# A change to a kernel

A Trainium2 kernel in raw Bass. Each change is traced through the code before it is run; then its result is given, and at the end why.

## The inputs

The reference program's inputs, by name, type and shape:

~~~text
x: float32 [8, 256, 512]
ctx_2048: float32 [8, 256, 512]
L0_attn_qkv_w: float32 [1536, 512]
L0_attn_qkv_b: float32 [1536]
L0_attn_gate_w: float32 [512, 512]
L0_attn_gate_b: float32 [512]
L0_attn_proj_w: float32 [512, 512]
L0_attn_proj_b: float32 [512]
L0_attn_norm_w: float32 [512]
L0_xattn_Wq: float32 [1024, 512]
L0_xattn_Wk: float32 [512, 128]
L0_xattn_Wv: float32 [512, 128]
L0_xattn_Wsk: float32 [512, 128]
L0_xattn_Wsv: float32 [512, 128]
L0_xattn_Wo: float32 [512, 512]
L0_ffn_base_w: float32 [512, 512]
L0_ffn_base_b: float32 [512]
L0_ffn_router_w: float32 [8, 512]
L0_ffn_router_b: float32 [8]
L0_ffn_lora_A: float32 [8, 512, 16]
L0_ffn_lora_B: float32 [8, 16, 512]
~~~

## The kernel

This version passes the check below. Parts that the changes do not touch are left out, as marked.

~~~python
from contextlib import ExitStack
import numpy as np
import concourse.bass as bass
from concourse import mybir
F32 = mybir.dt.float32
BF16 = mybir.dt.bfloat16
ALU = mybir.AluOpType
ACT = mybir.ActivationFunctionType
AX = mybir.AxisListType
P = 128
S = 32
NB, N, C = 8, 256, 512
T = N // P
KT = C // P
HA, DA = 16, 32
HT = P // DA
TOK = P // HA
GRP = P // TOK
# ... lines 19 to 25 left out
EARLY, LATE = 6, 4 + 2 + KVB + KT
BIG = -1.0e30
MAGIC = 12582912.0
EPS_RMS, EPS_LN = 1e-6, 1e-5
def constants():
    f = {}
# ... lines 32 to 58 stand in the diff
    b["rep"] = rep
    q, k = np.arange(S)[:, None], np.arange(S)[None, :]
    m = np.zeros((P, 2, 2, S))
    m[:S, 0] = np.where(k > q, 0.0, BIG)[:, None]
    m[:S, 1] = np.where(k <= q, 0.0, BIG)[:, None]
    b["mask_nat"] = m.reshape(P, -1)
    key = np.zeros((P, 2, 2, S))
    for r in range(2 * S):
        key[r, r // S, :, r % S] = 1
    b["key"] = key.reshape(P, -1)
    r = np.arange(2 * S)[:, None, None, None]
    qq = (np.arange(4)[:, None, None] * S + np.arange(S)[None, None, :])[None]
    ok = np.broadcast_to((qq - r >= 0) & (qq - r < WIN), (2 * S, 4, G, S))
    m = np.zeros((P, 4 * P))
    m[:2 * S] = np.where(ok, 0.0, BIG).reshape(2 * S, -1)
    b["mask_tr"] = m
    slope = (np.power(np.float32(2.0), (-8.0 * np.arange(HB, dtype=np.float32) / HB)) * np.float32(DB ** 0.5)).astype(np.float32)
    trunc = lambda v: (v.astype(np.float32).view(np.uint32) & 0xFFFF0000).view(np.float32)
    s1 = trunc(slope); s2 = trunc(slope - s1); s3 = slope - s1 - s2
    qx = np.zeros((HB, S)); qx[:, 3], qx[:, 4], qx[:, 5] = s1, s2, s3
    b["qx"] = np.broadcast_to(qx[None], (P, HB, S)).reshape(P, -1)
    kx = np.zeros((P, T, S)); kx[:, :, 0:3] = 1
    for t in range(T):
        kx[:, t, 3:6] = (np.arange(P) + P * t - N // 2)[:, None]
    b["kx"] = kx.reshape(P, -1)
    def pack(d):
# ... lines 85 to 87 left out
        return at, np.concatenate(list(d.values()), axis=1).astype(np.float32)
    return pack(f), pack(b)
def program(nc, d, out):
    (f_at, f_arr), (b_at, b_arr) = constants()
    ctx = ExitStack()
    with ctx:
        def sb(name, shape, dt=F32):
            return ctx.enter_context(nc.sbuf_tensor(name, shape, dt))
        class Signal:
            def __init__(self, name, per):
                self.sem = ctx.enter_context(nc.semaphore(name))
                self.per = per
            def upto(self, b, k=None):
                return self.per * b + (self.per if k is None else k)
            def __call__(self, eng, b, k=None):
                eng.wait_ge(self.sem, self.upto(b, k))
            def before(self, eng, b):
                if not (isinstance(b, int) and b == 0):
                    eng.wait_ge(self.sem, self.per * b)
        class Chain:
# ... lines 108 to 112 left out
            def link(self, ins):
                self.k += 1
                ins.then_inc(self.s.sem, 1)
                self.eng.wait_ge(self.s.sem, self.s.per * self.b + self.k)
            def end(self):
                assert self.k == self.s.per, (self.k, self.s.per)
        cf = sb("cf", [P, f_arr.shape[1]])
# ... lines 120 to 128 stand in the diff
        kx = bc("kx").rearrange("p (t c) -> p t c", t=T)
        qkv_sign = sb("qkv_sign", [P, KT, 3 * C], BF16)
        proj_sign = sb("proj_sign", [P, KT, C], BF16)
        base_t = sb("base_t", [P, KT, C])
        wq = sb("wq", [P, 2 * KT, C])
        wkv = sb("wkv", [P, 4, KT, P])
# ... lines 135 to 145 left out
        x_res = sb("x_res", [P, T, C])
        xq = sb("xq", [P, T, C], BF16)
        xq_t = sb("xq_t", [P, KT, N], BF16)
        st_a = sb("st_a", [P, 8, T])
        nat = sb("nat", [P, T, 3, C])
# ... lines 151 to 162 stand in the diff
        rinv_a = sb("rinv_a", [P, HA])
        out_a = sb("out_a", [P, T, C])
        q8 = out_a[:, :, :].rearrange("p t (n h) -> p t n h", h=HA)
        stats = sb("stats", [P, T, 6])
        mv_a = sb("mv_a", [P, T, 2])
# ... lines 168 to 201 left out
        ps = ctx.enter_context(nc.psum_tensor("ps", [P, 8, 512], F32))
        bank = lambda k: ps[:, k, :]
        bankb = lambda k: ps[:, k, :].bitcast(BF16)
# ... lines 205 to 227 left out
        xq_here = Signal("xq_here", 1)
        qkv_full = Signal("qkv_full", 6)
        nat_here = Signal("nat_here", 6)
        t8_here = Signal("t8_here", 6)
        vt_turn = Signal("vt_turn", 2)
# ... lines 233 to 239 stand in the diff
        s_max = Signal("s_max", 4)
        m_parts = Signal("m_parts", 2)
        m_turn = Signal("m_turn", 2)
        m_here = Signal("m_here", 2)
        st_full = Signal("st_full", 8)
        pa_here = Signal("pa_here", 8)
        oa_full = Signal("oa_full", 2)
        rec_full = Signal("rec_full", 1)
        outa_here = Signal("outa_here", 2)
# ... lines 249 to 313 left out
        def carried(eng, n):
            eng.sem_inc(carry[n], 1)
        ch = {n: Chain("ch_" + n, k) for n, k in dict(a1=2, a2=12, a3=4, a4=3, b1=4, b2=3, b3=2, b4=3, c1=15, c2=3).items()}
# ... lines 317 to 321 left out
        NEXT, A, B, C_ = -1, 0, 1, 2
# ... lines 323 to 336 left out
        def _(sp):
# ... lines 338 to 345 left out
            raw_load(1)
            sp.dma_start(cf[:, :], d["const_f"]).then_inc(const_in.sem, 16)
            early = [
                (qkv_bias[:, :], row(d["L0_attn_qkv_b"]).to_broadcast([P, 3 * C])),
                (proj_bias[:, :], row(d["L0_attn_proj_b"]).to_broadcast([P, C])),
# ... lines 351 to 357 stand in the diff
                if n == 1:
                    raw_load(2)
                sp.dma_start(dst, src).then_inc(w_in.sem, 16)
            raw_load(3)
            def late():
                raw_load(4)
                sp.dma_start(router_nat[:, :], d["L0_ffn_router_w"]).then_inc(rout_in.sem, 16)
                loads = [(wkv[:, n, :, :], d["L0_xattn_" + w].rearrange("(k p) n -> p k n", p=P))
                         for n, w in enumerate(("Wsk", "Wk", "Wsv", "Wv"))]
# ... lines 367 to 377 left out
            def a0(b):
                x_kept.before(sp, b)
                x_scaled.before(sp, b)
                a_max.before(sp, b)
                sp.dma_start(x_in[:, :, :], one(xv, b)).then_inc(x_here.sem, 16)
            def b1(b):
                ob_turn.before(sp, b)
                sp.dma_start(c_in[:, :, :], one(cv, b)).then_inc(c_here.sem, 16)
            def b2(b):
# ... lines 387 to 396 left out
            run(sp, [(NEXT, a0), (B, b2), (C_, c2), (A, b1)], late)
# ... lines 398 to 400 left out
        def _(pool):
# ... lines 402 to 408 left out
            def a0(b):
                a_max(pool, b)
                x_here(pool, b)
                x_round.before(pool, b)
                o_round.before(pool, b)
                carried(pool, "pool")
                for t in range(T):
                    ins = pool.tensor_scalar(y_a[:, t, :], x_in[:, t, :], st_a[:, 1, t:t + 1], 127.0, ALU.mult, ALU.mult)
                ins.then_inc(x_scaled.sem, 1)
            def a1(b):
                za_here.before(pool, b)
# ... lines 420 to 435 stand in the diff
                b_max(pool, b)
                x_round(pool, b)
                carried(pool, "pool")
                for t in range(T):
                    ins = pool.tensor_scalar(y_a[:, t, :], out_a[:, t, :], st_a[:, 5, t:t + 1], 127.0, ALU.mult, ALU.mult)
                ins.then_inc(o_scaled.sem, 1)
            def a4(b):
                va_here(pool, b)
                pool.tensor_tensor(rs_a[:, 3, :], rs_a[:, 2, :], neghalf, ALU.pow).then_inc(ra_here.sem, 1)
            def b4(b):
                vb_here(pool, b)
                pool.tensor_tensor(rs_b[:, 1, :], rs_b[:, 0, :], neghalf, ALU.pow).then_inc(rb_here.sem, 1)
            def c1(b):
                x2_turn(pool, b)
                for t in range(T):
                    ins = pool.tensor_tensor(z_c[:, t, :], x2[:, t, :], base_bias[:, :], ALU.add)
                ins.then_inc(x2_kept.sem, 1)
            def c2(b):
                vc_here(pool, b)
                pool.tensor_tensor(rs_c[:, 1, :], rs_c[:, 0, :], neghalf, ALU.pow).then_inc(rc_here.sem, 1)
            run(pool, [(A, a1), (C_, c1), (A, a3), (NEXT, a0), (C_, c2), (A, a4), (B, b4)])
        @block.scalar
        def _(act):
            act.dma_start(cb[:, 0:P], d["const_b"][:, 0:P]).then_inc(eye_in.sem, 16)
            act.dma_start(cb[:, P:], d["const_b"][:, P:]).then_inc(const_in.sem, 16)
# ... lines 461 to 465 left out
            for n in range(3):
                act.wait_ge(turned.sem, n + 1)
                act.activation(qkv_sign[:, :, n * C:(n + 1) * C].rearrange("p k (j o) -> p k j o", j=4),
                               ps[:, 2 * n:2 * n + 2, :].bitcast(BF16).rearrange("p b (k j o) -> p (b k) j o", k=2, j=4),
                               ACT.Copy).then_inc(kept.sem, 1)
            act.wait_ge(turned.sem, 4)
            act.activation(proj_sign[:, :, :].rearrange("p k (j o) -> p k j o", j=4),
                           ps[:, 6:8, :].bitcast(BF16).rearrange("p b (k j o) -> p (b k) j o", k=2, j=4),
                           ACT.Copy).then_inc(kept.sem, 1)
            def late():
                act.wait_ge(turned.sem, 5)
                act.activation(rl[:, :, 0:E], ps[:, 4, 0:KT * E].rearrange("p (k e) -> p k e", e=E), ACT.Copy).then_inc(kept.sem, 1)
                act.wait_ge(turned.sem, 6)
                act.activation(base_t[:, :, :], ps[:, 4:8, :], ACT.Copy).then_inc(kept.sem, 1)
            def a1(b):
                xq_turn(act, b)
                pr_full.before(act, b)
                act.activation(xq_t[:, :, :].rearrange("p k (t n) -> p t k n", t=T),
                               bankb(0).rearrange("p (t k n) -> p t k n", t=T, k=KT), ACT.Copy).then_inc(xq_here.sem, 1)
            def a1_q(b):
                qt_turn(act, b)
                act.activation(q_t[:, :, :], bank(1).rearrange("p (k n) -> p k n", k=KT), ACT.Copy).then_inc(qt_here.sem, 1)
            def a1_v(b):
                vt_turn(act, b)
                for t in range(T):
                    act.activation(v8t[t].rearrange("p (c a) d -> p a c d", a=HT),
# ... lines 492 to 504 stand in the diff
                act.activation(nat[:, t, 0, :], out_a[:, t, :], ACT.Square,
                               accum_out=st_a[:, 3, t:t + 1]).then_inc(sq_here.sem, 1)
            def a3_t(b):
                oq_turn(act, b)
                act.activation(xq_t[:, :, :].rearrange("p k (t n) -> p t k n", t=T),
                               bankb(0).rearrange("p (t k n) -> p t k n", t=T, k=KT), ACT.Copy).then_inc(oq_here.sem, 1)
            def b1_x1(b):
                for t in range(T):
                    x1_turn(act, b, t + 1)
                    act.activation(x1_t[:, :, t * P:(t + 1) * P], bank(6 + t).rearrange("p (k n) -> p k n", k=KT),
                                   ACT.Copy).then_inc(x1t_here.sem, 1)
            def b1_c(b):
                for t in range(T):
                    c_turn(act, b, t + 1)
                    act.activation(c_t[:, :, t * P:(t + 1) * P], bank(4 + t).rearrange("p (k n) -> p k n", k=KT),
                                   ACT.Copy).then_inc(ct_here.sem, 1)
            def b1_k(b, t):
# ... lines 522 to 524 left out
                else:
                    qb_turn.before(act, b)
                act.activation(kn[:, :, :, 0:DB], bank(4)[:, 0:2 * P].rearrange("p (s g d) -> p s g d", s=2, g=KVB),
                               ACT.Copy).then_inc(q_first.sem, 1)
            def b1_q(b, t):
# ... lines 530 to 532 left out
                act.activation(qn[:, :, 0:DB], bank(5).rearrange("p (h d) -> p h d", d=DB),
                               ACT.Copy).then_inc(q_first.sem, 1)
            def b1_keep(b, t):
                for n in range(4):
                    qb_turn(act, b, 6 * t + 2 + n + 1)
                    act.activation(qt_b[:, 4 * t:4 * t + 4, 2 * n:2 * n + 2, :].rearrange("p i g q -> p g i q"),
                                   bankb(6 + n % 2).rearrange("p (g i q) -> p g i q", g=2, i=4),
                                   ACT.Copy).then_inc(qb_act.sem, 1)
            def b2(b):
                mb_turn(act, b)
                act.activation(maxt_b[:, :, :], bankb(4)[0:3 * S, 0:2 * P].rearrange("p (a q) -> p a q", a=2),
                               ACT.Copy).then_inc(mb_here.sem, 1)
# ... lines 545 to 554 left out
            def b3_keep(b, r):
# ... lines 556 to 558 left out
                act.activation(o_tb[:, :, :], ps[:, 6:8, :].rearrange("p b (i n) -> p (b i) n", i=4),
                               ACT.Copy).then_inc(ob_here.sem, 1)
            def b4(b):
                of_turn(act, b)
                act.activation(o_fb[:, :, :].rearrange("p h (i q) -> p i h q", q=S),
                               ps[:, 6:8, :].rearrange("p b (i h q) -> p (b i) h q", h=G, q=S), ACT.Copy).then_inc(of_here.sem, 1)
            def c1_x2(b):
                for t in range(T):
                    x2_turn(act, b, t + 1)
                    act.activation(x2_t[:, :, t * P:(t + 1) * P], bank(6 + t).rearrange("p (k n) -> p k n", k=KT),
                                   ACT.Copy).then_inc(x2t_here.sem, 1)
# ... lines 570 to 572 left out
            def c2(b):
                gm_turn(act, b)
                act.activation(gm_t[:, :, :], bank(0)[:, 0:2 * P].rearrange("p (t n) -> p t n", t=T), ACT.Copy).then_inc(gmt_here.sem, 1)
            of = lambda f, n: lambda b: f(b, n)
            of = lambda f, *n: lambda b: f(b, *n)
            exps = lambda m: [(B, of(b3, m, 0)), (B, of(b3, m, 1))]
            run(act, [(B, b1_c), (C_, c1_x2), (B, b1_x1), (C_, c1), (A, a1_q), (B, of(b1_k, 0)), (B, of(b1_q, 0)),
                      (A, a1_v), (B, of(b1_k, 1)), (B, of(b1_keep, 0)), (B, of(b1_q, 1)), (B, of(b1_keep, 1)),
                      (A, of(a2_m, 0)), (A, of(a2_x, 0, range(4))), (A, of(a3_sq, 0)), (A, of(a2_m, 1)), (A, of(a2_x, 1, range(3))),
                      (B, b2), (A, of(a2_x, 1, [3]))] + exps(0) + [(A, of(a3_sq, 1)), (C_, c2)] + exps(1) + exps(2) + exps(3) + [(A, a3_t)]
                + [(B, of(b3, 4, 0)), (B, of(b3_keep, 0)), (B, of(b3, 4, 1))] + exps(5) + exps(6) + exps(7)
                + [(B, of(b3_keep, 1)), (NEXT, a1), (B, b4)], late)
        @block.tensor
        def _(pe):
            pe.wait_ge(eye_in.sem, 16)
            for n in range(4):
                pe.wait_ge(signed.sem, n + 1)
                for k in range(KT):
                    for j in range(4):
                        mm = pe.transpose(bankb(2 * n + k // 2)[:, (k % 2) * C + j * P:(k % 2) * C + (j + 1) * P],
                                          sgn[n % 2][:, j, k * P:(k + 1) * P], eyeb)
# ... lines 594 to 597 left out
            pe.matmul(bank(3)[:, 0:4], ones, abs_sums[:, :], start=True, stop=True).then_inc(total.sem, 1)
# ... lines 599 to 602 left out
            def late():
                pe.wait_ge(rout_in.sem, 16)
                for k in range(KT):
                    mm = pe.transpose(bank(4)[:, k * E:(k + 1) * E], router_nat[0:E, k * P:(k + 1) * P], eye[0:E, 0:E])
# ... lines 607 to 609 left out
                for k in range(KT):
                    for j in range(4):
                        mm = pe.transpose(bank(4 + k)[:, j * P:(j + 1) * P], raw[0][:, j, k * P:(k + 1) * P], eye)
# ... lines 613 to 615 left out
            def a1(b):
# ... lines 617 to 619 left out
                for t in range(T):
                    for k in range(KT):
                        mm = pe.transpose(bankb(0)[:, t * C + k * P:t * C + (k + 1) * P], xq[:, t, k * P:(k + 1) * P], eyeb)
                mm.then_inc(xq_turn.sem, 1)
            def a1_qkv(b, t, which=range(3)):
                if t == 0 and 0 in which:
                    xq_here(pe, b)
                    za_here.before(pe, b)
# ... lines 628 to 634 left out
            def a1_state(b):
                nat_here(pe, b, 4)
                for k in range(KT):
                    mm = pe.transpose(bank(1)[:, k * P:(k + 1) * P], nat[:, 1, 0, k * P:(k + 1) * P], eye)
# ... lines 639 to 644 left out
            def a1_v(b, t):
# ... lines 646 to 650 left out
                t8_here(pe, b, 3 * t + 3)
                carried(pe, "pe")
                for j in range(GRP):
                    c, a = j // HT, j % HT
                    mm = pe.transpose(bank(a)[:, (t * 4 + c) * DA:(t * 4 + c + 1) * DA],
                                      v8[a * S:(a + 1) * S, c * TOK:(c + 1) * TOK, :].rearrange("p n h -> p (n h)"),
# ... lines 657 to 696 stand in the diff
                        for f in range(KT):
                            mm = pe.matmul(bank(2)[:, f * P:(f + 1) * P], q_t[:, f, :], kv_bd[:, f, :], start=True, stop=True)
                        mm.then_inc(rec_full.sem, 1)
            def a3_t(b):
                o_round(pe, b)
                for t in range(T):
                    for k in range(KT):
                        mm = pe.transpose(bankb(0)[:, t * C + k * P:t * C + (k + 1) * P], xq[:, t, k * P:(k + 1) * P], eyeb)
# ... lines 705 to 713 left out
            def b1_x1(b):
                x2t_here.before(pe, b)
                for t in range(T):
                    x1_here(pe, b, t + 1)
                    for k in range(KT):
                        mm = pe.transpose(bank(6 + t)[:, k * P:(k + 1) * P], x1[:, t, k * P:(k + 1) * P], eye)
                    mm.then_inc(x1_turn.sem, 1)
            def b1_c(b):
                c_here(pe, b)
                zb_here.before(pe, b)
                for t in range(T):
                    for k in range(KT):
                        mm = pe.transpose(bank(4 + t)[:, k * P:(k + 1) * P], c_in[:, t, k * P:(k + 1) * P], eye)
# ... lines 727 to 756 left out
            def b1_kt(b, t):
# ... lines 758 to 760 left out
                for half in range(2):
                    if t:
                        qb_act(pe, b, 3 + half)
                    for g in range(4):
                        for src in range(2):
                            o = bankb(6 + half)[:, g * C // 2:(g + 1) * C // 2].rearrange("p (c s k) -> p c s k", s=2, k=S)[:, :, src, :]
                            mm = pe.transpose(o, kn[:, src, 4 * half + g, :], eyeb)
                    mm.then_inc(qb_turn.sem, 1)
            def b1_qt(b, t, quarters):
                q_slots(pe, b, 2 * t + 2)
                for q in quarters:
# ... lines 772 to 775 left out
                    for g in range(2):
                        for hh in range(G):
                            o = bankb(6 + q % 2)[:, g * C:(g + 1) * C].rearrange("p (i h q) -> p i h q", i=4, h=G)[:, :, hh, :]
                            mm = pe.transpose(o, qn[:, (2 * q + g) * G + hh, :], eyeb)
                    mm.then_inc(qb_turn.sem, 1)
            def b2(b, i):
# ... lines 782 to 798 left out
            def b2_max(b):
                mb_parts(pe, b)
                for a in range(2):
                    mm = pe.transpose(bankb(4)[0:3 * S, a * P:(a + 1) * P], maxp_b[:, a, :, :, :].rearrange("p a i g -> p (a i g)"), eyeb)
                mm.then_inc(mb_turn.sem, 1)
            def b3_s(b, m, half):
# ... lines 805 to 828 left out
            def b3_back(b, r):
                ob_here(pe, b, r + 1)
                for i in range(QB):
                    k = 4 * r + i // 4 if r else 3 * (i // 4)
                    mm = pe.transpose(bank(k)[:, (i % 4) * P:(i % 4 + 1) * P], o_tb[:, i, :], eye)
                mm.then_inc(ob_turn.sem, 1)
            def b4_on(b):
                on_here(pe, b)
                for i in range(QB):
                    mm = pe.transpose(bank(6 + i // 4)[:, (i % 4) * P:(i % 4 + 1) * P], on_b[:, i, :, :].rearrange("p g d -> p (g d)"), eye)
# ... lines 839 to 844 left out
            def c1_x2(b):
                for t in range(T):
                    x2_here(pe, b, t + 1)
                    for k in range(KT):
                        mm = pe.transpose(bank(6 + t)[:, k * P:(k + 1) * P], x2[:, t, k * P:(k + 1) * P], eye)
# ... lines 850 to 856 left out
            def c2_gates(b):
                zc_here.before(pe, b)
                if isinstance(b, int) and b + 2 >= NB:
                    za_here(pe, NB - 1)
                else:
                    outa_here(pe, b + 2)
                gm_here(pe, b)
                for t in range(T):
                    mm = pe.transpose(bank(0)[:, t * P:(t + 1) * P], gm[:, t, :], eye)
# ... lines 866 to 873 left out
            of = lambda f, n: lambda b: f(b, n)
            of = lambda f, *n: lambda b: f(b, *n)
            def attend(m, *between):
                return [(B, of(b3_s, m, 0)), (B, of(b3_w, m - 1)), (B, of(b3_s, m, 1)), *between]
            run(pe, [(B, b1_c), (A, of(a1_qkv, 1)), (C_, c1_x2), (B, b1_x1), (C_, c1), (B, b1_v),
# ... lines 879 to 892 stand in the diff
                + [(B, of(b3_w, 7)), (NEXT, a1), (B, of(b3_back, 1)), (NEXT, of(a1_qkv, 0, [0])), (B, b4_on),
                   (NEXT, of(a1_qkv, 0, [1])), (B, of(b4, 0)), (B, of(b4, 1)), (NEXT, of(a1_qkv, 0, [2]))], late)
        @block.vector
        def _(dve):
            for n in range(4):
# ... lines 898 to 907 left out
            link0(dve.tensor_scalar(wscale[:, 0:1], wscale[:, 2:3], 1.0 / (3 * C * C), 1e-5, ALU.mult, ALU.max))
            link0(dve.tensor_scalar(wscale[:, 1:2], wscale[:, 3:4], 1.0 / (C * C), 1e-5, ALU.mult, ALU.max))
            link0(dve.tensor_scalar(wscale[:, 0:2], wscale[:, 0:2], 1.0 / 127.0, None, ALU.mult))
# ... lines 911 to 913 left out
            def a0(b):
# ... lines 915 to 918 left out
                c.link(dve.tensor_scalar(st_a[:, 0, :], st_a[:, 7, :], 1e-5, None, ALU.max))
                dve.reciprocal(st_a[:, 1, :], st_a[:, 0, :]).then_inc(a_max.sem, 1)
                c.link(dve.tensor_scalar(st_a[:, 2, :], st_a[:, 0, :], wscale[:, 0:1], None, ALU.mult))
                c.end()
            def a0_round(b):
                x_scaled(dve, b)
                oq_turn.before(dve, b)
                dve.tensor_scalar(xq[:, :, :], y_a[:, :, :], MAGIC, MAGIC, ALU.add, ALU.subtract).then_inc(x_round.sem, 1)
            def a1_nat(b, t, which=range(3)):
                for w in which:
                    qkv_full(dve, b, 3 * t + w + 1)
                    dve.scalar_tensor_tensor(nat[:, t, w, :], bank(1 + w), st_a[:, 2, t:t + 1], qkv_bias[:, w * C:(w + 1) * C],
                                             ALU.mult, ALU.add).then_inc(nat_here.sem, 1)
            def a1_t8(b, t, which):
                if t == 0:
                    x1_here.before(dve, b)
                for w in which:
                    dst = (q8[:, t, :, :], k8[:, t, :, :], v8[:, :, :])[w]
# ... lines 937 to 939 left out
                    dve.transpose(dst.rearrange("p n h -> p h n"), nat[:, t, w, :].rearrange("p (h d) -> p h d", d=DA)).then_inc(t8_here.sem, 1)
            def a1_state(b):
                kv_full(dve, b)
                for s in range(HT):
                    ins = dve.tensor_copy(kv_bd[s * S:(s + 1) * S, :, s * S:(s + 1) * S],
                                          bank(2)[s * S:(s + 1) * S, :].rearrange("p (k n) -> p k n", k=KT)[:, :, s * S:(s + 1) * S])
                ins.then_inc(kv_here.sem, 1)
            def a2_max(b, t):
# ... lines 948 to 965 stand in the diff
                    c.link(dve.transpose(out_a[:, t, :].rearrange("p (h d) -> p h d", d=DA), back(0)))
                    c.link(dve.reciprocal(rinv_a[:, :], sum_a[:, :, 0]))
                    ins = dve.tensor_tensor(out_a[:, t, :].rearrange("p (h d) -> p h d", d=DA),
                                            out_a[:, t, :].rearrange("p (h d) -> p h d", d=DA),
                                            rinv_a[:, :].unsqueeze(2).to_broadcast([P, HA, DA]), ALU.mult)
                    if t == 0:
                        ins.then_inc(outa_here.sem, 1)
                    else:
# ... lines 974 to 976 left out
                        dve.tensor_tensor(out_a[:, t, :], bank(2), out_a[:, t, :], ALU.add).then_inc(outa_here.sem, 1)
                        c.end()
            def a3(b):
                c = ch["a3"]; c.start(dve, b)
                sq_here(dve, b)
                dve.tensor_scalar(rs_a[:, 0, :], st_a[:, 3, :], 1.0 / C, EPS_RMS, ALU.mult, ALU.add).then_inc(ms_here.sem, 1)
                rms_here(dve, b)
                for t in range(T):
                    ins = dve.scalar_tensor_tensor(out_a[:, t, :], out_a[:, t, :], rs_a[:, 1, t:t + 1], norm_w[:, :], ALU.mult, ALU.mult)
                c.link(ins)
                c.link(dve.tensor_reduce(st_a[:, 7, :], out_a[:, :, :], AX.X, ALU.max, apply_absolute_value=True))
                c.link(dve.tensor_scalar(st_a[:, 4, :], st_a[:, 7, :], 1e-5, None, ALU.max))
                dve.reciprocal(st_a[:, 5, :], st_a[:, 4, :]).then_inc(b_max.sem, 1)
                c.link(dve.tensor_scalar(st_a[:, 6, :], st_a[:, 4, :], wscale[:, 1:2], None, ALU.mult))
# ... lines 991 to 993 left out
                dve.tensor_scalar(xq[:, :, :], y_a[:, :, :], MAGIC, MAGIC, ALU.add, ALU.subtract).then_inc(o_round.sem, 1)
            def a3_z(b):
                x_kept(dve, b)
                for t in range(T):
                    pr_full(dve, b, t + 1)
                    dve.scalar_tensor_tensor(out_a[:, t, :], bank(1 + t), st_a[:, 6, t:t + 1], x_res[:, t, :], ALU.mult, ALU.add).then_inc(za_here.sem, 1)
            def norm_stats(c, z, mv, rs, row, here):
                for t in range(T):
                    c.link(dve.bn_stats(stats[:, t, :], z[:, t, :]))
                carried(dve, "dve")
                for t in range(T):
                    ins = dve.bn_aggr(mv[:, t, :], stats[:, t, :])
                c.link(ins)
                dve.tensor_scalar(rs[:, row, :], mv[:, :, 1], EPS_LN, None, ALU.add).then_inc(here.sem, 1)
            def norm_apply(b, z, mv, rs, row, rstd, dst, done):
                rstd(dve, b)
                for t in range(T):
                    ins = dve.tensor_scalar(dst[:, t, :], z[:, t, :], mv[:, t, 0:1], rs[:, row + 1, t:t + 1], ALU.subtract, ALU.mult)
# ... lines 1012 to 1018 left out
            def a4(b):
                x2_here.before(dve, b)
# ... lines 1021 to 1024 left out
            def b1_k(b, t):
# ... lines 1026 to 1032 left out
                dve.tensor_tensor(kr, bank(4)[:, 0:2 * P].rearrange("p (h d) -> p h d", d=DB), k1[:, :, 0:DB], ALU.subtract).then_inc(q_read.sem, 1)
# ... lines 1034 to 1037 left out
                c.link(dve.tensor_copy(k1[:, :, DB:2 * DB], kr))
                dve.tensor_tensor(k1[:, :, 2 * DB:3 * DB], kr, k1[:, :, DB:2 * DB], ALU.subtract).then_inc(q_slots.sem, 1)
            def b1_q(b, t):
# ... lines 1041 to 1043 left out
                dve.tensor_tensor(qr, bank(5).rearrange("p (h d) -> p h d", d=DB), qn[:, :, 0:DB], ALU.subtract).then_inc(q_read.sem, 1)
# ... lines 1045 to 1049 left out
                c.link(dve.tensor_copy(qn[:, :, 3 * DB:4 * DB], qr))
                dve.tensor_tensor(qn[:, :, 5 * DB:6 * DB], qr, qn[:, :, 3 * DB:4 * DB], ALU.subtract).then_inc(q_slots.sem, 1)
                if t == T - 1:
                    c.end()
            def b1_keep(b, t):
                for n in range(2):
                    qb_turn(dve, b, 6 * t + n + 1)
                    dve.tensor_copy(kt_b[:, 4 * n:4 * n + 4, 4 * t:4 * t + 4, :],
                                    bankb(6 + n).rearrange("p (g c k) -> p g c k", g=4, c=4)).then_inc(kb_dve.sem, 1)
            def b2(b, i):
                cols = (min(i, 2) + 1) * 2 * S
                for half in range(2):
                    sb_full(dve, b, 2 * i + half + 1)
                    dve.tensor_reduce(max_b[:, 0, i, 4 * half:4 * half + 4],
                                      ps[:, 4 + 2 * half:6 + 2 * half, :].rearrange("p b (g n) -> p (b g) n", g=2)[:, :, 0:cols],
                                      AX.X, ALU.max).then_inc(sb_max.sem, 1)
            def b2_max(b):
                c = ch["b2"]; c.start(dve, b)
# ... lines 1068 to 1070 left out
                for a in range(2):
                    ins = dve.tensor_scalar(maxp_b[:, a, 0, :, :], m0[:, a], -1.0, None, ALU.mult)
                c.link(ins)
                for a in range(2):
                    ins = dve.scalar_tensor_tensor(m1[:, a], m0[:, a], -1.0, maxp_b[:, a, 0, :, :], ALU.mult, ALU.subtract)
                c.link(ins)
                for a in range(2):
                    ins = dve.tensor_copy(maxp_b[:, a, 1, :, :], m1[:, a])
                c.link(ins)
                for a in range(2):
                    ins = dve.tensor_tensor(maxp_b[:, a, 2, :, :], m1[:, a], maxp_b[:, a, 1, :, :], ALU.subtract)
                ins.then_inc(mb_parts.sem, 1)
                c.end()
            def b3(b, r):
# ... lines 1085 to 1093 left out
                c.link(ins)
                for n in range(2):
                    ins = dve.tensor_tensor(on_b[:, 4 * n:4 * n + 4, 4 * r:4 * r + 4, :], o[n][:, :, :, 0:DB],
                                            rinv_b[:, 4 * n:4 * n + 4, :].unsqueeze(3).to_broadcast([P, 4, 4, DB]), ALU.mult)
# ... lines 1098 to 1108 left out
            def b4_x2(b):
                y_sent.before(dve, b)
                norm_apply(b, x1, mv_b, rs_b, 0, rb_here, x2, x2_here)
            def c1(b):
# ... lines 1113 to 1116 left out
                rmp = ramp.unsqueeze(1).to_broadcast([P, T, E])
                pl = bank(0).rearrange("p (t n) -> p t n", t=T)
                c.link(dve.tensor_tensor(gr(0), pl[:, :, 0:E], router_bias[:, :].unsqueeze(1).to_broadcast([P, T, E]), ALU.add))
                c.link(dve.tensor_reduce(gs_c[:, 0, :], gr(0), AX.X, ALU.max))
                dve.tensor_tensor(gr(1), gr(0), wide(0), ALU.subtract).then_inc(lg_here.sem, 1)
                ex_here(dve, b)
                at = 2
                for n in range(2):
                    c.link(dve.tensor_reduce(gs_c[:, 1 + n, :], gr(at), AX.X, ALU.max))
                    c.link(dve.tensor_tensor(gr(3), gr(at), wide(1 + n), ALU.is_equal))
                    c.link(dve.tensor_tensor(gr(4), gr(3), rmp, ALU.mult))
                    c.link(dve.tensor_reduce(gs_c[:, 3, :], gr(4), AX.X, ALU.max))
                    c.link(dve.tensor_tensor(gr(6 + n), gr(4), wide(3), ALU.is_equal))
                    if n == 0:
                        c.link(dve.scalar_tensor_tensor(gr(5), gr(6), -2.0, gr(2), ALU.mult, ALU.add))
                        at = 5
                c.link(dve.tensor_tensor(gr(8), gr(6), gr(7), ALU.add))
                c.link(dve.tensor_tensor(gr(9), gr(8), gr(2), ALU.mult))
# ... lines 1135 to 1137 left out
                dve.scalar_tensor_tensor(gr(10), gr(9), SCALING, wide(5), ALU.mult, ALU.mult).then_inc(g1.sem, 1); g1(dve, b, 3)
                gm_turn.before(dve, b)
                for t in range(T):
                    ins = dve.tensor_tensor(gm[:, t, :].rearrange("p (e r) -> p e r", e=E), pl[:, t, E:E + P].rearrange("p (e r) -> p e r", e=E),
                                            g_c[:, 10, t, :].unsqueeze(2).to_broadcast([P, E, R]), ALU.mult)
# ... lines 1143 to 1150 left out
                zc_here(dve, b)
                norm_stats(c, z_c, mv_c, rs_c, 0, vc_here)
                c.end()
                norm_apply(b, z_c, mv_c, rs_c, 0, rc_here, z_c, y_here)
            of = lambda f, *n: lambda b: f(b, *n)
            of = lambda f, *n: lambda b: f(b, *n)
# ... lines 1157 to 1164 stand in the diff
        "L0_xattn_Wq", "L0_xattn_Wk", "L0_xattn_Wv", "L0_xattn_Wsk", "L0_xattn_Wsv", "L0_xattn_Wo",
        "L0_ffn_base_w", "L0_ffn_base_b", "L0_ffn_router_w", "L0_ffn_router_b", "L0_ffn_lora_A", "L0_ffn_lora_B"]
def kernel(**inputs):
    import ml_dtypes
    import concourse.bacc as bacc
    from concourse.bass_utils import run_bass_kernel_spmd
    nc = bacc.Bacc("TRN2", target_bir_lowering=False, num_devices=1)
    (_, f_arr), (_, b_arr) = constants()
    arrays = {name: np.ascontiguousarray(inputs[name]) for name in _INS}
    arrays["const_f"] = f_arr
    arrays["const_b"] = b_arr.astype(ml_dtypes.bfloat16)
# ... lines 1176 to 1181 left out
~~~

## The check

Each version is built for the chip and then run in the instruction-level simulator with its race detector on. The run must end, and the outputs must be finite and agree with the reference within bounds. A version can fail by a data race, a semaphore race, a deadlock, NaN or inf, wrong values, a read of memory that it has not written, or a refusal by the build. The simulator fills memory that was never written with NaN and refuses most reads of bytes that still belong to an earlier tile. The race detector takes semaphore waits and drains, with what follows from them, as order. Queue order serves between TensorE's matmuls and transposes, except in the row-tile case below; on another engine it does not order a compute instruction's write after an earlier compute instruction's read, whatever the distance. It also counts as data races, when nothing orders them, two engines on one PSUM bank and 32-partition quadrant, reads included; two matmuls from different row tiles of one tiling mode into one bank and quadrant; and two Pool instructions in which different Q7 cores both read or both write the same 16 partitions, the cores being counted from each operand's start partition. A wait on an engine's compute instruction covers its earlier compute instructions. Most reads of SBUF or PSUM bytes last written under another tensor's name are refused, padding included.

## Change 1, to the kernel above

~~~diff
--- before.py
+++ after.py
@@ -32,27 +32,25 @@
     f["eye"] = np.eye(P)
     f["ones"] = np.ones((P, P))
     f["ramp"] = np.broadcast_to(np.arange(E, 0, -1.0), (P, E))
-    f["strip"] = np.repeat(np.eye(HT), S, axis=0)
     f["neghalf"] = np.full((P, 2), -0.5)
     b = {}
     b["eye"] = np.eye(P)
     tok = np.arange(P) // HA
-    sel = np.zeros((P, GRP, P))
-    for p in range(3):
-        for j in range(GRP):
-            sel[p * GRP + j, j, :] = 1
+    sel = np.zeros((HT, S, HT, P))
+    for c in range(HT):
+        sel[:, 3 * c:3 * c + 3, c, :] = 1
     for r in range(TOK):
-        sel[3 * GRP + r, :, :] = tok == r
+        sel[:, 3 * HT + r, :, :] = tok == r
     b["sel"] = sel.reshape(P, -1)
-    low = np.zeros((P, P))
+    low = np.zeros((P, HT, S))
     for r in range(TOK):
-        low[3 * GRP + r] = np.where(tok == r, 0.0, BIG)
-    b["maxt0"] = low
-    tokhot, other = np.zeros((P, P)), np.zeros((P, 4, P))
+        low[:, :, 3 * HT + r] = np.where(tok == r, 0.0, BIG)[:, None]
+    b["maxp0"] = low.reshape(P, -1)
+    tokhot, other = np.zeros((HT, S, P)), np.zeros((HT, S, 4, P))
     for r in range(TOK):
-        tokhot[r] = tok == r
-        other[r] = np.where(tok == r, 0.0, BIG)
-    b["tokhot"], b["other"] = tokhot, other.reshape(P, -1)
+        tokhot[:, r] = tok == r
+        other[:, r] = np.where(tok == r, 0.0, BIG)
+    b["tokhot"], b["other"] = tokhot.reshape(P, -1), other.reshape(P, -1)
     rep = np.zeros((P, P))
     for q in range(S):
         rep[q, q::S] = 1
@@ -120,9 +118,9 @@
         cb = sb("cb", [P, b_arr.shape[1]], BF16)
         fc = lambda n: cf[:, f_at[n][0]:f_at[n][0] + f_at[n][1]]
         bc = lambda n: cb[:, b_at[n][0]:b_at[n][0] + b_at[n][1]]
-        eye, ones, ramp, strip, neghalf = fc("eye"), fc("ones"), fc("ramp"), fc("strip"), fc("neghalf")
+        eye, ones, ramp, neghalf = fc("eye"), fc("ones"), fc("ramp"), fc("neghalf")
         eyeb, rep, key, mask_tr = bc("eye"), bc("rep"), bc("key"), bc("mask_tr")
-        sel = bc("sel").rearrange("p (h g) -> p h g", h=GRP)
+        sel = bc("sel").rearrange("p (c g) -> p c g", c=HT)
         tokhot, other = bc("tokhot"), bc("other")
         mask_nat = bc("mask_nat").rearrange("p (r k) -> p r k", r=2)
         qx = bc("qx").rearrange("p (h c) -> p h c", h=HB)
@@ -151,12 +149,12 @@
         y_a = nat[:, :, 1, :]
         q_t = sb("q_t", [P, KT, P])
         k8 = sb("k8", [P, T, S, HA])
-        q_bd = sb("q_bd", [P, 4, HT, P])
         v8t = [nat[:, t, t, :].rearrange("p (j d) -> p j d", j=GRP) for t in range(T)]
         kv_bd = sb("kv_bd", [P, KT, P])
         p_a = sb("p_a", [P, HA, P])
-        max_a = sb("max_a", [P, 3, HA])
-        maxp_a = sb("maxp_a", [P, 3, HA], BF16)
+        max_a = sb("max_a", [P, 2, HT, HT])
+        maxp_a = sb("maxp_a", [P, HT, S], BF16)
+        piece = [maxp_a[:, :, p:3 * HT:3] for p in range(3)]
         maxt_a = sb("maxt_a", [P, P], BF16)
         sum_a = sb("sum_a", [P, HA, DA])
         v8 = sum_a[:, :, :].rearrange("p a b -> p (a b)").rearrange("p (n h) -> p n h", h=HA)
@@ -233,7 +231,6 @@
         vt_here = Signal("vt_here", 2)
         qt_turn = Signal("qt_turn", 1)
         qt_here = Signal("qt_here", 1)
-        bd_here = Signal("bd_here", 2)
         kv_full = Signal("kv_full", 1)
         kv_here = Signal("kv_here", 1)
         s_full = Signal("s_full", 4)
@@ -351,7 +348,7 @@
                 (norm_w[:, :], row(d["L0_attn_norm_w"]).to_broadcast([P, C])),
                 (base_bias[:, :], row(d["L0_ffn_base_b"]).to_broadcast([P, C])),
                 (router_bias[:, :], row(d["L0_ffn_router_b"]).to_broadcast([P, E])),
-                (maxt_a[:, :], d["const_b"][:, b_at["maxt0"][0]:b_at["maxt0"][0] + P]),
+                (maxp_a[:, :, :], d["const_b"][:, b_at["maxp0"][0]:b_at["maxp0"][0] + P].rearrange("p (a s) -> p a s", a=HT)),
             ]
             assert len(early) == EARLY
             for n, (dst, src) in enumerate(early):
@@ -420,16 +417,6 @@
                 for t in range(T):
                     ins = pool.tensor_tensor(x_res[:, t, :], x_in[:, t, :], proj_bias[:, :], ALU.add)
                 ins.then_inc(x_kept.sem, 1)
-                for t in range(T):
-                    t8_here(pool, b, 3 * t + 1)
-                    if t:
-                        st_full(pool, b, 4)
-                    else:
-                        st_full.before(pool, b)
-                    carried(pool, "pool")
-                    for s in range(HT):
-                        ins = pool.tensor_scalar(q_bd[:, :, s, :], q8[:, t, :, :].rearrange("p (c n) h -> p c (n h)", c=4), strip[:, s:s + 1], 1.0, ALU.mult, ALU.mult)
-                    ins.then_inc(bd_here.sem, 1)
             def a3(b):
                 ms_here(pool, b)
                 pool.tensor_tensor(rs_a[:, 1, :], rs_a[:, 0, :], neghalf, ALU.pow).then_inc(rms_here.sem, 1)
@@ -492,13 +479,13 @@
                                    ps[:, 0:4, t * P:(t + 1) * P].rearrange("p a (c d) -> p a c d", c=4), ACT.Copy).then_inc(vt_here.sem, 1)
             def a2_m(b, t):
                 m_turn(act, b, t + 1)
-                act.activation(maxt_a[0:3 * GRP, :], bankb(3)[0:3 * GRP, 0:P], ACT.Copy).then_inc(m_here.sem, 1)
-            def a2_x(b, t, quarters):
-                for c in quarters:
-                    st_full(act, b, 4 * t + c + 1)
-                    if c == 0 and t == 1:
+                act.activation(maxt_a[:, :], bankb(3)[:, 0:P], ACT.Copy).then_inc(m_here.sem, 1)
+            def a2_x(b, t, strips):
+                for a in strips:
+                    st_full(act, b, 4 * t + a + 1)
+                    if a == 0 and t == 1:
                         oa_full(act, b, 1)
-                    act.activation(p_a[:, c * HT:(c + 1) * HT, :], bank(c).rearrange("p (h n) -> p h n", h=HT),
+                    act.activation(p_a[:, a * HT:(a + 1) * HT, :], bank(a).rearrange("p (h n) -> p h n", h=HT),
                                    ACT.Exp, scale=DA ** -0.5).then_inc(pa_here.sem, 1)
             def a3_sq(b, t):
                 outa_here(act, b, t + 1)
@@ -657,40 +644,49 @@
                                       eye[a * S:(a + 1) * S, a * S:(a + 1) * S])
                 mm.then_inc(vt_turn.sem, 1)
             def a2_s(b, t, quarters):
-                    bd_here(pe, b, t + 1)
                     t8_here(pe, b)
-                    if t == 0:
-                        vt_here(pe, b)
+                    if 0 in quarters:
+                        if t == 0:
+                            vt_here(pe, b)
+                        else:
+                            outa_here(pe, b, 1)
+                        for a in range(HT):
+                            rows = slice(a * S, (a + 1) * S)
+                            pe.matmul(bank(a), tokhot[rows, :], other[rows, :], start=True, stop=False)
                     for c in quarters:
-                        if t and c == 0:
-                            outa_here(pe, b, 1)
-                        pe.matmul(bank(c), tokhot, other, start=True, stop=False)
+                        toks = slice(c * TOK, (c + 1) * TOK)
                         for a in range(HT):
-                            mm = pe.matmul(bank(c)[:, a * P:(a + 1) * P], q_bd[:, c, a, :],
-                                           k8[:, t, c * TOK:(c + 1) * TOK, :].rearrange("p n h -> p (n h)"),
-                                           start=False, stop=(a == HT - 1))
-                        if c % 2:
-                            mm.then_inc(s_full.sem, 1)
+                            rows = slice(a * S, (a + 1) * S)
+                            mm = pe.matmul(bank(a)[:, c * P:(c + 1) * P], q8[rows, t, toks, :].rearrange("p n h -> p (n h)"),
+                                           k8[rows, t, toks, :].rearrange("p n h -> p (n h)"), start=False, stop=(c == HT - 1))
+                            if c == HT - 1 and a % 2:
+                                mm.then_inc(s_full.sem, 1)
             def a2_m(b, t):
                     m_parts(pe, b, t + 1)
                     carried(pe, "pe")
-                    pe.transpose(bankb(3)[0:3 * GRP, 0:P], maxp_a[:, :, :].rearrange("p a h -> p (a h)"), eyeb).then_inc(m_turn.sem, 1)
+                    pe.transpose(bankb(3)[:, 0:P], maxp_a[:, :, :].rearrange("p a s -> p (a s)"), eyeb).then_inc(m_turn.sem, 1)
             def a2_x(b, t, quarters):
-                    m_here(pe, b, t + 1)
+                    if 0 in quarters:
+                        m_here(pe, b, t + 1)
                     for c in quarters:
+                        toks = slice(c * TOK, (c + 1) * TOK)
                         for a in range(HT):
-                            pe.matmul(bank(c)[:, a * P:(a + 1) * P], sel[0:3 * GRP + TOK, c * HT + a, :], maxt_a[0:3 * GRP + TOK, :],
-                                      start=(a == 0), stop=False)
-                        pe.matmul(bank(c), k8[:, t, c * TOK:(c + 1) * TOK, :].rearrange("p n h -> p (n h)"),
-                                  q_bd[:, c, :, :].rearrange("p a n -> p (a n)"), start=False, stop=True).then_inc(st_full.sem, 1)
+                            rows = slice(a * S, (a + 1) * S)
+                            pe.matmul(bank(a)[:, c * P:(c + 1) * P], sel[rows, c, :], maxt_a[rows, :], start=(c == 0), stop=False)
+                        for a in range(HT):
+                            rows = slice(a * S, (a + 1) * S)
+                            mm = pe.matmul(bank(a)[:, c * P:(c + 1) * P], k8[rows, t, toks, :].rearrange("p n h -> p (n h)"),
+                                           q8[rows, t, toks, :].rearrange("p n h -> p (n h)"), start=False, stop=(c == HT - 1))
+                            if c == HT - 1:
+                                mm.then_inc(st_full.sem, 1)
             def a2_v(b, t):
+                    pa_here(pe, b, 4 * t + 4)
                     for c in range(4):
-                        pa_here(pe, b, 4 * t + max(c + 1, 2))
                         for a in range(HT):
                             pe.matmul(bank(0)[a * S:(a + 1) * S, c * P:(c + 1) * P], v8t[t][:, c * HT + a, :],
-                                      p_a[:, c * HT + a, :], start=True, stop=True)
+                                      p_a[:, a * HT + c, :], start=True, stop=True)
                         for a in range(HT):
-                            mm = pe.matmul(bank(1)[a * S:(a + 1) * S, c * P:(c + 1) * P], ones[:, 0:S], p_a[:, c * HT + a, :],
+                            mm = pe.matmul(bank(1)[a * S:(a + 1) * S, c * P:(c + 1) * P], ones[:, 0:S], p_a[:, a * HT + c, :],
                                            start=True, stop=True)
                     mm.then_inc(oa_full.sem, 1)
                     if t == 1:
@@ -879,14 +875,13 @@
                      (A, a1_state), (B, of(b1_k, 0)), (B, of(b1_q, 0)), (A, of(a1_v, 0)), (B, of(b1_kt, 0)), (A, of(a1_v, 1)),
                      (B, of(b1_k, 1)), (B, of(b1_q, 1, [0, 1, 2, 3])), (B, of(b1_qt, 0, [0, 1])), (B, of(b1_q, 1, [4, 5])),
                      (B, of(b1_qt, 0, [2])), (B, of(b1_q, 1, [6])), (B, of(b1_qt, 0, [3])), (B, of(b1_q, 1, [7])),
-                     (A, of(a2_s, 0, [2])), (B, of(b1_kt, 1)), (A, of(a2_s, 0, [3])), (B, of(b1_qt, 1, [0, 1])),
-                     (A, of(a2_s, 0, [0])), (B, of(b1_qt, 1, [2])), (A, of(a2_s, 0, [1])), (B, of(b1_qt, 1, [3])),
-                     (B, of(b2, 0)), (A, of(a2_m, 0)), (A, of(a2_x, 0, [0])), (B, of(b2, 1)), (A, of(a2_x, 0, [1])),
-                     (B, of(b2, 2)), (A, of(a2_x, 0, [2])), (A, of(a2_x, 0, [3])), (A, of(a2_v, 0)), (B, of(b2, 3)),
-                     (A, of(a2_s, 1, [2, 3])), (B, of(b2, 4)), (A, of(a2_s, 1, [0, 1])), (B, of(b2, 5)), (A, of(a2_m, 1)),
-                     (A, of(a2_x, 1, [0])), (B, of(b2, 6)),
-                     (A, of(a2_x, 1, [1])), (B, of(b2, 7)), (A, of(a2_x, 1, [2])), (B, b2_max), (A, of(a2_x, 1, [3])),
-                     (A, of(a2_v, 1)), (B, of(b3_s, 0, 0)), (B, of(b3_s, 0, 1)), (C_, c2_gates)]
+                     (B, of(b1_kt, 1)), (B, of(b1_qt, 1, [0, 1])), (A, of(a2_s, 0, [0, 1, 2, 3])),
+                     (B, of(b1_qt, 1, [2])), (B, of(b1_qt, 1, [3])),
+                     (B, of(b2, 0)), (B, of(b2, 1)), (A, of(a2_m, 0)), (B, of(b2, 2)), (A, of(a2_x, 0, range(HT))),
+                     (B, of(b2, 3)), (B, of(b2, 4)), (A, of(a2_v, 0)), (B, of(b2, 5)),
+                     (A, of(a2_s, 1, range(HT))), (B, of(b2, 6)), (B, of(b2, 7)), (A, of(a2_m, 1)),
+                     (A, of(a2_x, 1, range(HT))), (B, b2_max),
+                     (B, of(b3_s, 0, 0)), (B, of(b3_s, 0, 1)), (A, of(a2_v, 1)), (C_, c2_gates)]
                 + attend(1, (C_, of(c2, 0, 0))) + attend(2, (C_, of(c2, 0, 1))) + attend(3, (A, a3_t), (C_, of(c2, 1, 0)))
                 + attend(4, (C_, of(c2, 1, 1))) + attend(5, (A, of(a3, 0))) + attend(6, (A, of(a3, 1)), (B, of(b3_back, 0)))
                 + attend(7)
@@ -948,18 +943,18 @@
                     c = ch["a2"]
                     if t == 0:
                         c.start(dve, b)
-                    for n, k in enumerate((2, 0)):
+                    for n in range(2):
                         s_full(dve, b, 2 * t + n + 1)
-                        dve.tensor_reduce(max_a[:, 0, k * HT:(k + 2) * HT], ps[:, k:k + 2, :].rearrange("p b (h n) -> p (b h) n", h=HT),
+                        dve.tensor_reduce(max_a[:, 0, 2 * n:2 * n + 2, :],
+                                          ps[:, 2 * n:2 * n + 2, :].rearrange("p a (c n) -> p a c n", c=HT),
                                           AX.X, ALU.max).then_inc(s_max.sem, 1)
                     s_max(dve, b, 2 * t + 2)
-                    c.link(dve.tensor_scalar(maxp_a[:, 0, :], max_a[:, 0, :], -1.0, None, ALU.mult))
-                    c.link(dve.scalar_tensor_tensor(max_a[:, 1, :], max_a[:, 0, :], -1.0, maxp_a[:, 0, :], ALU.mult, ALU.subtract))
-                    c.link(dve.tensor_copy(maxp_a[:, 1, :], max_a[:, 1, :]))
-                    dve.tensor_tensor(maxp_a[:, 2, :], max_a[:, 1, :], maxp_a[:, 1, :], ALU.subtract).then_inc(m_parts.sem, 1)
+                    c.link(dve.tensor_scalar(piece[0], max_a[:, 0, :, :], -1.0, None, ALU.mult))
+                    c.link(dve.scalar_tensor_tensor(max_a[:, 1, :, :], max_a[:, 0, :, :], -1.0, piece[0], ALU.mult, ALU.subtract))
+                    c.link(dve.tensor_copy(piece[1], max_a[:, 1, :, :]))
+                    dve.tensor_tensor(piece[2], max_a[:, 1, :, :], piece[1], ALU.subtract).then_inc(m_parts.sem, 1)
             def a2_out(b, t):
                     c = ch["a2"]
-                    bd_here(dve, b)
                     oa_full(dve, b, t + 1)
                     back = lambda k: bank(k).rearrange("p (n h) -> p h n", h=HA)
                     c.link(dve.transpose(sum_a[:, :, :], back(1)))
@@ -1157,8 +1152,8 @@
             run(dve, [(A, of(a1_t8, 0, (0, 1, 2))), (A, of(a1_nat, 1)), (A, of(a1_t8, 1, (0, 1))), (C_, c1),
                       (B, b1_v), (A, a1_state), (B, of(b1_k, 0)), (A, of(a1_t8, 1, (2,))), (B, of(b1_q, 0)), (B, of(b1_keep, 0)),
                       (B, of(b1_k, 1)), (B, of(b1_q, 1)), (B, of(b1_keep, 1)),
-                      (A, of(a2_max, 0)), (B, of(b2, 0)), (B, of(b2, 1)), (B, of(b2, 2)), (B, of(b2, 3)), (A, of(a2_out, 0)),
-                      (B, of(b2, 4)), (A, of(a2_max, 1)), (B, of(b2, 5)), (B, of(b2, 6)), (B, of(b2, 7)),
+                      (A, of(a2_max, 0)), (B, of(b2, 0)), (B, of(b2, 1)), (B, of(b2, 2)), (B, of(b2, 3)), (B, of(b2, 4)),
+                      (A, of(a2_out, 0)), (B, of(b2, 5)), (A, of(a2_max, 1)), (B, of(b2, 6)), (B, of(b2, 7)),
                       (B, b2_max), (A, of(a2_out, 1)), (A, a3), (NEXT, a0), (NEXT, a0_round), (C_, c2), (A, a3_z), (B, of(b3, 0)),
                       (A, a4_stats), (B, of(b3, 1)), (NEXT, of(a1_nat, 0, [0, 1])), (B, of(b4_z, 0)), (B, of(b4_z, 1)), (B, b4), (NEXT, of(a1_nat, 0, [2])), (B, b4_x2), (A, a4)])
 _INS = ["x", "ctx_2048", "L0_attn_qkv_w", "L0_attn_qkv_b", "L0_attn_proj_w", "L0_attn_proj_b", "L0_attn_norm_w",
~~~

### Trace

1. Hunks in order.
- Constants: `strip` goes; `sel` becomes [HT,S,HT,P]; `maxt0` becomes `maxp0` [P,HT,S]; `tokhot` and `other` are repeated per 32-row strip.
- Views: `sel` is split with c=HT.
- Buffers: `q_bd` goes; `max_a` is [P,2,4,4]; `maxp_a` is [P,4,32] bf16 with strided views `piece`.
- `bd_here` goes.
- The early DMA fills `maxp_a` instead of `maxt_a`.
- Pool `a1` loses the `q_bd` block, its waits and two `carried(pool, "pool")` calls.
- ACT `a2_m` copies all 128 partitions of bank 3; `a2_x` indexes by strip.
- PE `a2_s` and `a2_x` become K=32 matmuls, strip a into bank a; `a2_m` transposes 128 columns; `a2_v` waits for four `pa_here`.
- PE order changes.
- DVE `a2_max` reduces banks 0-1, then 2-3; `a2_out` loses `bd_here(dve, b)`; DVE order changes.

Sizes: HT=4, TOK=8, GRP=16, S=32.

2. Layout. `piece[p] = maxp_a[:, :, p:12:3]` holds slots p, p+3, p+6, p+9, so quarter c, piece p lies at slot 3c+p of strip a. After the transpose, row 32a+3c+p of `maxt_a` holds it, and `sel[:, 3c:3c+3, c, :] = 1` sums those three rows. Slots 12..19 carry the token mask from `maxp0`, matched by `sel[:, 12+r]`. Slots 20..31 are zero on both sides. The DMA writes all of `maxp_a`, the pieces never touch slots 12..31, and ACT writes all of `maxt_a` before `m_here`. No unwritten byte is read. `max_a[:, 0, a, c]` comes from bank a, columns c, consistent with `piece` [P,a,c]. `p_a[:, a*4+c]` is bank a, quarter c, and `a2_v` pairs it with `v8t[t][:, c*HT+a]`, as ACT `a1_v` lays it out. The indices agree.

3. Flags. `a2_s`: one `start=True` matmul covers all of bank a (128 partitions, 512 columns), and the score matmuls add. `a2_x`: c=0 `sel` has `start=True` and clears the bank's bits; c=1..3 `sel` lands on clear bits and overwrites; `k8` adds. The Trainium skill, "PSUM — Partial Sum Buffer", gives this idiom for groups on disjoint columns. Operands start at partitions 0/32/64/96 on both sides, which are legal tile rows. In both functions row tile a writes only bank a.

4. Counts per batch. `s_full`: c=3, a=1,3, two t: 4. `st_full`: 4 per t, 8. `pa_here`: ACT runs `range(4)`, `range(3)`, `[3]`: 8. Chain a2 keeps its links. Pool `carried` drops from 4 to 2 calls per batch; the declaration of `carry` is in omitted lines.

5. Does a row tile meet another row tile in one bank? `a1_v` has the same mapping: rows a*32 into `bank(a)`, and `a2_s(0)` waits `vt_here`, after ACT read banks 0-3. PE `a2_m` into bank 3 waits `m_parts`, which follows `s_max` 2, so both reduces and all score matmuls are done. `a2_x` waits `m_here`, after ACT's read of bank 3. `a2_v` waits `pa_here` 4t+4, which follows `st_full` 4t+4 and therefore every `a2_x` matmul. These close by semaphores.

6. `a2_s(1)` after `a2_v(0)`: it waits `outa_here(pe, b, 1)`, which follows `oa_full` 1 and the DVE transposes of banks 0 and 1. Banks 2 and 3 were last read by ACT Exp, covered by the `pa_here` 4 wait earlier on PE. All four banks are free.

7. Reduce of banks 0-1 against PE. `s_full` 1 fires on c=3, a=1, which covers the last writes to banks 0 and 1; PE then writes banks 2 and 3 only. The DVE reads different banks. ACT strip a waits `st_full` 4t+a+1, the final write to bank a; later writes go to higher banks.

8. What did the removed waits protect?
- Pool's `st_full` waits guarded `q_bd`, which is gone.
- `bd_here(dve, b)` guarded `q8` (an alias of `out_a`) against the write in `a2_out`. Now PE reads `q8[:, t]` in `a2_s` and `a2_x`; `a2_out(t)` writes `out_a[:, t]` only after `oa_full` t+1, an increment on a later matmul that covers those reads. ACT `a3_sq(0)` reads `out_a[:, 0]` only; PE reads `q8[:, 1]`. DVE `a3` writes both halves after `a2_out(1)`.
- `bd_here(pe, ...)` also ordered PE after pool's `x_kept` work; `a2_s` touches none of those buffers. `t8_here(pe, b)` covers all six transposes for `q8` and `k8`.
- `maxt_a` at t=1 is rewritten after `m_turn` 2, which covers `a2_x(0)`. `piece` at t=1 is rewritten after `s_full` 3, later on PE than the t=0 transpose. For the next batch `s_full` covers it again.
- First read of `maxp_a` after the DMA: `EARLY` stays 6; the `w_in` waits are in omitted lines.

9. Cycle search, t=0. PE: `b1_kt(1)`, `b1_qt(1,[0,1])`, `a2_s(0)`, `b1_qt(1,2)`, `b1_qt(1,3)`, `b2(0)`, `b2(1)`, `a2_m(0)`. DVE `a2_max(0)` needs only `s_full` 1,2. PE `b2` waits are omitted; from the banks (4-7 each i) they depend on `sb_max` and the keeps. DVE runs `a2_max(0)` before `b2(0)`, and PE issued `a2_s(0)` earlier. ACT finishes `b1_keep(1)` before `a2_m(0)`, and PE issues all `b1_qt` first. No cycle.

10. Middle. PE `b2(2)`, `a2_x(0)`, `b2(3)`, `b2(4)`, `a2_v(0)`, `b2(5)`, `a2_s(1)`. DVE: `b2(0..4)`, `a2_out(0)`, `b2(5)`, `a2_max(1)`. `a2_v(0)` needs ACT strips 0-3, which need only `st_full` 1..4. PE `b2(5)` needs DVE `b2(4)`, which precedes `a2_out(0)`. `a2_s(1)` needs `a2_out(0)`, which needs `a2_v(0)`, already issued. PE `b2(6)` needs DVE `b2(5)`; `b2(7)` needs DVE `b2(6)`, after `a2_max(1)`, which needs `a2_s(1)`, issued. ACT `a3_sq(0)` waits `outa_here` 1, then `a2_m(1)`. All met.

11. Tail. PE: `a2_x(1)`, `b2_max`, `b3_s(0,0)`, `b3_s(0,1)`, `a2_v(1)`. ACT: strips 0-2, `b2`, strip 3, exps(0). ACT `b2` needs `mb_turn`, from PE `b2_max`, from DVE `b2_max`, which precedes `a2_out(1)`. `b3_s(0)` needs `mb_here`, given by ACT `b2`. `a2_v(1)` needs strip 3, just after. No cycle. Suspicion: `b3_s(0,·)` now precedes `a2_v(1)` and so lacks the `pa_here` 8 wait; if it writes banks 0-3 it would meet strip 3's read of bank 3. Its body is omitted. Printed code shows banks 0-2 read by `a2_out(1)` after that point in the passing order too, and `c2_gates` using bank 0, so nothing printed places it there.

12. `a2_v(1)` writes bank 2 (`rec`) after `pa_here` 8, so strip 2's read is finished. SBUF shrinks by the 8 KiB of `q_bd`, more than the constants change.

13. Weighing. No printed line yields a fault. The riskiest new accesses are the row-tiled matmuls into banks 0-3, closed by `vt_here`, `outa_here(pe, b, 1)` and `m_here`, and the `out_a` overwrite, closed by `oa_full(dve, b, t + 1)`. Open points lie in omitted lines: the `carry` count, the `w_in` wait and the banks of `b3_s`. A pass is expected.

Verdict before the run: it passes the check (chance of passing: 66 in 100).

### Result

The version passed the check. It also gave the right result on a Trainium2 chip.

## Why change 1 passed

A near version failed with a data race:

~~~text
PsumBankConflict: PSUM bank conflict (core 0): DVE READ(ps) and the earlier PE WRITE(ps) both use PSUM bank 0, partitions 0-31, and nothing orders them: the earlier instruction is PE instruction #174 and engine DVE is only synchronized with PE instructions through #169.
Prior Instruction I-1341 :  PE Matmult out=[dt.float32@ps_set+384:[[4096, 128], [1, 128]]] in=[dt.float32@k8_set+384:[[1024, 32], [1, 128]], dt.float32@out_a_set+384:[[1024, 32], [1, 128]]] start_tensor_calc=False stop_tensor_calc=True tile_size=(32, 128) tile_position=(0, 0) 
[cut]
~~~

From that version to this one (the hunks that bear on the fault; 3 others are left out):

~~~diff
--- before.py
+++ after.py
@@ -481,10 +481,10 @@
                 m_turn(act, b, t + 1)
                 act.activation(maxt_a[:, :], bankb(3)[:, 0:P], ACT.Copy).then_inc(m_here.sem, 1)
-            def a2_x(b, t, quarters):
-                for c in quarters:
-                    st_full(act, b, 4 * t + c + 1)
-                    if c == 0 and t == 1:
+            def a2_x(b, t, strips):
+                for a in strips:
+                    st_full(act, b, 4 * t + a + 1)
+                    if a == 0 and t == 1:
                         oa_full(act, b, 1)
-                    act.activation(p_a[:, c * HT:(c + 1) * HT, :], ps[:, 0:HT, c * P:(c + 1) * P],
+                    act.activation(p_a[:, a * HT:(a + 1) * HT, :], bank(a).rearrange("p (h n) -> p h n", h=HT),
                                    ACT.Exp, scale=DA ** -0.5).then_inc(pa_here.sem, 1)
             def a3_sq(b, t):
@@ -660,6 +660,6 @@
                             mm = pe.matmul(bank(a)[:, c * P:(c + 1) * P], q8[rows, t, toks, :].rearrange("p n h -> p (n h)"),
                                            k8[rows, t, toks, :].rearrange("p n h -> p (n h)"), start=False, stop=(c == HT - 1))
-                        if c % 2:
-                            mm.then_inc(s_full.sem, 1)
+                            if c == HT - 1 and a % 2:
+                                mm.then_inc(s_full.sem, 1)
             def a2_m(b, t):
                     m_parts(pe, b, t + 1)
@@ -677,13 +678,14 @@
                             mm = pe.matmul(bank(a)[:, c * P:(c + 1) * P], k8[rows, t, toks, :].rearrange("p n h -> p (n h)"),
                                            q8[rows, t, toks, :].rearrange("p n h -> p (n h)"), start=False, stop=(c == HT - 1))
-                        mm.then_inc(st_full.sem, 1)
+                            if c == HT - 1:
+                                mm.then_inc(st_full.sem, 1)
             def a2_v(b, t):
+                    pa_here(pe, b, 4 * t + 4)
                     for c in range(4):
-                        pa_here(pe, b, 4 * t + c + 1)
                         for a in range(HT):
                             pe.matmul(bank(0)[a * S:(a + 1) * S, c * P:(c + 1) * P], v8t[t][:, c * HT + a, :],
-                                      p_a[:, c * HT + a, :], start=True, stop=True)
+                                      p_a[:, a * HT + c, :], start=True, stop=True)
                         for a in range(HT):
-                            mm = pe.matmul(bank(1)[a * S:(a + 1) * S, c * P:(c + 1) * P], ones[:, 0:S], p_a[:, c * HT + a, :],
+                            mm = pe.matmul(bank(1)[a * S:(a + 1) * S, c * P:(c + 1) * P], ones[:, 0:S], p_a[:, a * HT + c, :],
                                            start=True, stop=True)
                     mm.then_inc(oa_full.sem, 1)
@@ -945,6 +946,6 @@
                     for n in range(2):
                         s_full(dve, b, 2 * t + n + 1)
-                        dve.tensor_reduce(max_a[:, 0, :, 2 * n:2 * n + 2],
-                                          ps[:, 0:HT, 2 * n * P:2 * (n + 1) * P].rearrange("p a (c n) -> p a c n", c=2),
+                        dve.tensor_reduce(max_a[:, 0, 2 * n:2 * n + 2, :],
+                                          ps[:, 2 * n:2 * n + 2, :].rearrange("p a (c n) -> p a c n", c=HT),
                                           AX.X, ALU.max).then_inc(s_max.sem, 1)
                     s_max(dve, b, 2 * t + 2)
~~~

The easiest place to break was the hand-over of PSUM banks 0-3 from the score matmuls of `a2_s` to the reduces of `a2_max`. With strip a in `bank(a)`, every quarter c writes all four banks, so a bank is complete only at c=3.

The rule is in the Trainium skill, "PSUM — Partial Sum Buffer": two engines on one bank and quadrant collide even at different columns, so the guard goes by bank.

Two lines keep it. `if c == HT - 1 and a % 2` raises `s_full` at c=3, a=1 and a=3. Each reduce reads whole banks, `ps[:, 2 * n:2 * n + 2, :]`, so the first one reads banks 0-1 after their last write.

The near version signalled on `if c % 2` and read `ps[:, 0:HT, 2 * n * P:2 * (n + 1) * P]`: columns 0-255 of all four banks after c=1, with c=2 and c=3 still to be written. The message names I-1341, output at `ps_set+384` (3·128, so c=3), tile position (0, 0), bank 0. The DVE read is not named in the lines shown, but the numbers fix it as the n=0 reduce: n=1 waits past c=3, and #169 lies five matmuls before #174, at c=1, a=3, where `s_full` 1 was raised.

The ACT read `ps[:, 0:HT, c * P:(c + 1) * P]` had the same shape of fault (not run to that point). `if c == HT - 1` on `st_full` with `bank(a)` removes it.

The trace in hindsight. Step 7 decided it: `s_full` 1 follows the last writes to banks 0 and 1, and `st_full` the last write to bank a. Step 13 left this hand-over out of its riskiest accesses.

One phrase of step 7 is false: "PE then writes banks 2 and 3 only". After those two matmuls, `b1_qt(1, [2])` and `b1_qt(1, [3])` write banks 6 and 7. The reduce reads neither, so the conclusion stands.

Steps 4, 8, 9, 10 and 11 rested on left-out lines: `carry`, the `w_in` waits, the waits of PE `b2`, and the banks of `b3_s`. The pass settles these for the check.

To carry over. When a change remaps matmul outputs so that each loop trip writes a column slice of several PSUM banks, check that every reader on another engine is ordered against every write to each bank and 32-partition quadrant it touches, not just against those to its own columns.
